# Filler matmuls on TensorE at several stages of the gated cross-attention and MoE kernel, with paced fillers before the expert phase

A Trainium2 kernel in raw Bass, reviewed for correctness before it was run.

## The reference

~~~python
import numpy as np
import jax
import jax.numpy as jnp
def _softmax(x, axis=-1):
    return jax.nn.softmax(x, axis=axis)
def _gelu(x):
    return jax.nn.gelu(x, approximate=True)
def _silu(x):
    return jax.nn.silu(x)
def _sigmoid(x):
    return jax.nn.sigmoid(x)
def _layernorm(x, axis=-1, eps=1e-05):
    m = jnp.mean(x, axis=axis, keepdims=True)
    v = jnp.var(x, axis=axis, keepdims=True)
    return (x - m) / jnp.sqrt(v + eps)
def _scatter_add(tgt, idx, src, axis=0):
    return tgt.at[idx].add(src)
def _segment_sum(src, seg, n):
    return jax.ops.segment_sum(src, seg, n)
kernel_name = 'mk_flamingo_gated_d1_seqx_r8_84c938'
def setup_inputs(seed: int=0):
    np.random.seed(seed)
    _w = jnp.asarray
    def _rec_inputs():
        import jax
        import jax.numpy as jnp
        _rk = jax.random.key(seed)
        x = -0.0002928 + 1 * jax.random.normal(jax.random.fold_in(_rk, 1), (32, 128, 128), jnp.float32)
        _lenS = 128 - jax.random.randint(jax.random.fold_in(_rk, 7), (32,), 0, max(1, 128 // 4) + 1, jnp.int32)
        _lenS2 = 128 - jax.random.randint(jax.random.fold_in(_rk, 8), (32,), 0, max(1, 128 // 4) + 1, jnp.int32)
        _ctx_1024P = jax.random.normal(jax.random.fold_in(_rk, 11), (32, 16, 128), jnp.float32)
        _ctx_1024c = jax.random.dirichlet(jax.random.fold_in(_rk, 511), 0.3 * jnp.ones((16,), jnp.float32), (32, 128))
        _ctx_1024t = jnp.einsum('bsk,bkd->bsd', _ctx_1024c, _ctx_1024P)
        _ctx_1024t = _ctx_1024t * jax.lax.rsqrt(jnp.mean(jnp.square(_ctx_1024t)) + 1e-12) * 0.953939
        ctx_1024 = -1.39393e-06 + 0.999914 * (_ctx_1024t + 0.3 * jax.random.normal(jax.random.fold_in(_rk, 611), (32, 128, 128), jnp.float32))
        _g = jax.random.normal(jax.random.fold_in(_rk, 9001), (2, 1), jnp.float32)
        _g = jnp.sign(_g) * jnp.maximum(jnp.abs(_g), 1.0) + (_g == 0) * 1.0
        g_xattn = _g[0]
        g_ffn = _g[1]
        return (x, ctx_1024, g_xattn, g_ffn)
    x, ctx_1024, g_xattn, g_ffn = _rec_inputs()
    def _L0_xattn_setup():
        import jax, jax.numpy as jnp
        import numpy as np
        DIM = 128
        HEADS = 16
        HEAD_DIM = DIM // HEADS
        SCALE = HEAD_DIM ** (-0.5)
        B, N, S = (2, 256, 256)
        def _slice_head(x, W_qkv, b_qkv, idx):
            b, l, _ = x.shape
            qkv = (x @ W_qkv + b_qkv).reshape(b, l, 3, HEADS, HEAD_DIM)
            return jnp.transpose(qkv[:, :, idx], (0, 2, 1, 3))
        key = jax.random.key(seed)
        ks = jax.random.split(key, 5)
        return {'query': jax.random.normal(ks[0], (B, N, DIM), dtype=jnp.float32), 'key': jax.random.normal(ks[1], (B, S, DIM), dtype=jnp.float32), 'value': jax.random.normal(ks[2], (B, S, DIM), dtype=jnp.float32), 'W_qkv': jax.random.normal(ks[3], (DIM, 3 * DIM), dtype=jnp.float32) * DIM ** (-0.5), 'b_qkv': jnp.zeros((3 * DIM,), dtype=jnp.float32), 'W_out': jax.random.normal(ks[4], (DIM, DIM), dtype=jnp.float32) * DIM ** (-0.5), 'b_out': jnp.zeros((DIM,), dtype=jnp.float32)}
    _L0_xattn_all = _L0_xattn_setup()
    _L0_xattn_in = {k: v for k, v in _L0_xattn_all.items() if k in ('W_qkv', 'b_qkv', 'W_out', 'b_out')}
    del _L0_xattn_all
    def _L0_ffn_setup():
        import jax, jax.numpy as jnp
        import numpy as np
        def _moe_forward(x, Wg, W1, b1, W2, b2):
            B, S, H = x.shape
            E = Wg.shape[1]
            tokens = x.reshape(-1, H)
            T = tokens.shape[0]
            C = -(-T // E)
            logits = tokens @ Wg
            gates = jax.nn.softmax(logits, axis=-1)
            idx = jnp.argmax(gates, axis=1)
            mask1 = jax.nn.one_hot(idx, E, dtype=gates.dtype)
            locations1 = jnp.cumsum(mask1, axis=0) - 1.0
            mask1 = mask1 * (locations1 < C).astype(gates.dtype)
            loc_s = jnp.sum(locations1 * mask1, axis=1).astype(jnp.int32)
            gates1 = jnp.sum(gates * mask1, axis=1)
            loc_oh = jax.nn.one_hot(loc_s, C, dtype=gates.dtype)
            dispatch = mask1[:, :, None] * loc_oh[:, None, :]
            combine = gates1[:, None, None] * dispatch
            expert_in = jnp.einsum('tec,th->ech', dispatch, tokens)
            hidden = jax.nn.relu(jnp.einsum('ech,ehf->ecf', expert_in, W1) + b1[:, None, :])
            expert_out = jnp.einsum('ecf,efh->ech', hidden, W2) + b2[:, None, :]
            out = jnp.einsum('tec,ech->th', combine, expert_out)
            return out.reshape(B, S, H)
        key = jax.random.key(seed)
        ks = jax.random.split(key, 6)
        B, S, H, F, E = (4, 256, 128, 512, 8)
        x = jax.random.normal(ks[0], (B, S, H), dtype=jnp.float32)
        Wg = jax.random.normal(ks[1], (H, E), dtype=jnp.float32) * (1.0 / np.sqrt(H))
        W1 = jax.random.normal(ks[2], (E, H, F), dtype=jnp.float32) * (1.0 / np.sqrt(H))
        b1 = jnp.zeros((E, F), dtype=jnp.float32)
        W2 = jax.random.normal(ks[3], (E, F, H), dtype=jnp.float32) * (1.0 / np.sqrt(F))
        b2 = jnp.zeros((E, H), dtype=jnp.float32)
        return {'x': x, 'Wg': Wg, 'W1': W1, 'b1': b1, 'W2': W2, 'b2': b2}
    _L0_ffn_all = _L0_ffn_setup()
    _L0_ffn_in = {k: v for k, v in _L0_ffn_all.items() if k in ('Wg', 'W1', 'b1', 'W2', 'b2')}
    del _L0_ffn_all
    return {'x': x, 'ctx_1024': ctx_1024, 'g_xattn': g_xattn, 'g_ffn': g_ffn, 'L0_xattn_W_qkv': _L0_xattn_in['W_qkv'], 'L0_xattn_b_qkv': _L0_xattn_in['b_qkv'], 'L0_xattn_W_out': _L0_xattn_in['W_out'], 'L0_xattn_b_out': _L0_xattn_in['b_out'], 'L0_ffn_Wg': _L0_ffn_in['Wg'], 'L0_ffn_W1': _L0_ffn_in['W1'], 'L0_ffn_b1': _L0_ffn_in['b1'], 'L0_ffn_W2': _L0_ffn_in['W2'], 'L0_ffn_b2': _L0_ffn_in['b2']}
def reference(x, ctx_1024, g_xattn, g_ffn, L0_xattn_W_qkv, L0_xattn_b_qkv, L0_xattn_W_out, L0_xattn_b_out, L0_ffn_Wg, L0_ffn_W1, L0_ffn_b1, L0_ffn_W2, L0_ffn_b2):
    import jax
    import jax.numpy as jnp
    def _L0_xattn_ref(query, key, value, W_qkv, b_qkv, W_out, b_out):
        import jax, jax.numpy as jnp
        import numpy as np
        DIM = 128
        HEADS = 16
        HEAD_DIM = DIM // HEADS
        SCALE = HEAD_DIM ** (-0.5)
        B, N, S = (2, 256, 256)
        def _slice_head(x, W_qkv, b_qkv, idx):
            b, l, _ = x.shape
            qkv = (x @ W_qkv + b_qkv).reshape(b, l, 3, HEADS, HEAD_DIM)
            return jnp.transpose(qkv[:, :, idx], (0, 2, 1, 3))
        q = _slice_head(query, W_qkv, b_qkv, 0)
        k = _slice_head(key, W_qkv, b_qkv, 1)
        v = _slice_head(value, W_qkv, b_qkv, 2)
        attn = jnp.einsum('bhnd,bhsd->bhns', q, k) * SCALE
        attn = jax.nn.softmax(attn, axis=-1)
        out = jnp.einsum('bhns,bhsd->bhnd', attn, v)
        out = jnp.transpose(out, (0, 2, 1, 3)).reshape(query.shape[0], query.shape[1], DIM)
        return out @ W_out + b_out
    def _L0_ffn_ref(x, Wg, W1, b1, W2, b2):
        import jax, jax.numpy as jnp
        import numpy as np
        def _moe_forward(x, Wg, W1, b1, W2, b2):
            B, S, H = x.shape
            E = Wg.shape[1]
            tokens = x.reshape(-1, H)
            T = tokens.shape[0]
            C = -(-T // E)
            logits = tokens @ Wg
            gates = jax.nn.softmax(logits, axis=-1)
            idx = jnp.argmax(gates, axis=1)
            mask1 = jax.nn.one_hot(idx, E, dtype=gates.dtype)
            locations1 = jnp.cumsum(mask1, axis=0) - 1.0
            mask1 = mask1 * (locations1 < C).astype(gates.dtype)
            loc_s = jnp.sum(locations1 * mask1, axis=1).astype(jnp.int32)
            gates1 = jnp.sum(gates * mask1, axis=1)
            loc_oh = jax.nn.one_hot(loc_s, C, dtype=gates.dtype)
            dispatch = mask1[:, :, None] * loc_oh[:, None, :]
            combine = gates1[:, None, None] * dispatch
            expert_in = jnp.einsum('tec,th->ech', dispatch, tokens)
            hidden = jax.nn.relu(jnp.einsum('ech,ehf->ecf', expert_in, W1) + b1[:, None, :])
            expert_out = jnp.einsum('ecf,efh->ech', hidden, W2) + b2[:, None, :]
            out = jnp.einsum('tec,ech->th', combine, expert_out)
            return out.reshape(B, S, H)
        return _moe_forward(x, Wg, W1, b1, W2, b2)
    x = x + jnp.tanh(g_xattn[0]) * _L0_xattn_ref(_layernorm(x, axis=-1), ctx_1024, ctx_1024, L0_xattn_W_qkv, L0_xattn_b_qkv, L0_xattn_W_out, L0_xattn_b_out)
    x = x + jnp.tanh(g_ffn[0]) * _L0_ffn_ref(_layernorm(x, axis=-1), L0_ffn_Wg, L0_ffn_W1, L0_ffn_b1, L0_ffn_W2, L0_ffn_b2)
    return x
_drawn_inputs = setup_inputs
def setup_inputs(seed=0):
    import zlib
    import numpy as np
    out = dict(_drawn_inputs(seed))
    spreads = {'L0_xattn_b_qkv': (0.0, 0.1),
     'L0_xattn_b_out': (0.0, 0.1),
     'L0_ffn_b1': (0.0, 0.36),
     'L0_ffn_b2': (0.0, 0.1)}
    factors = {}
    for name, (base, spread) in spreads.items():
        noise = np.random.default_rng([zlib.crc32(name.encode()), seed]).standard_normal(out[name].shape)
        drawn = base * np.exp(spread * noise) if base else spread * noise
        out[name] = jnp.asarray(drawn.astype(out[name].dtype))
    for name, factor in factors.items():
        out[name] = (out[name] * factor).astype(out[name].dtype)
    return out
~~~

## The kernel before

This version passed the check below.

Parts that the change does not touch are left out, as marked.

~~~python
import struct
from contextlib import ExitStack
import concourse.bass as bass
from concourse import mybir
F32 = mybir.dt.float32
BF16 = mybir.dt.bfloat16
U32 = mybir.dt.uint32
ALU = mybir.AluOpType
ACT = mybir.ActivationFunctionType
AX = mybir.AxisListType
P = 128
GB = 4
EPS = 1e-5
Q_PARTS = (0, 0, 0, 1, 1, 2)
K_PARTS = (0, 1, 2, 0, 1, 0)
REC = P + 4
ONES_B = struct.unpack("<f", struct.pack("<I", 0x3F803F80))[0]
def flamingo_kernel(nc, x, ctx_in, g_xattn, g_ffn, w_qkv, b_qkv, w_out, b_out, wg, w1, b1, w2, b2, consts, out):
    B, L, D = x.shape
    E, _, F = w1.shape
    T = B * L
    CAP = -(-T // E)
    DE = D + E
    GATE, CODE, MEAN, DEV, NORMED = DE - 2, DE - 1, DE, DE + 1, DE + 2
    HEADS = 16
    HD = D // HEADS
    HV = 32
    SCALE = float(HD) ** -0.5
    NG = B // GB
    LG = NG - 1
    GT = GB * L
    SLOTS = len(Q_PARTS)
    HALF = P // 2
    HH = HEADS // 2
    KR = HALF - 2
    FC = F // P
    ET = CAP // P
    NONE = 2 * T
    FIRST, LAST = -8, 4 * (NG - 1) + 11
    assert L == P and D == P and CAP == 4 * P and F == 4 * P and E == 8
    with ExitStack() as ctx:
        def sb(name, shape, dt=F32):
            return ctx.enter_context(nc.sbuf_tensor(name, shape, dt))
        def ps(name, banks=2):
            return ctx.enter_context(nc.psum_tensor(name, [P, banks, 512], F32))
        def sem(name):
            return ctx.enter_context(nc.semaphore(name))
        def sem2(name):
            return [sem(name + "0"), sem(name + "1")]
        rec_dram = nc.dram_tensor("rec_dram", (T, REC), F32).ap()
        S = ps("S")
        TS = ps("TS")
        O = ps("O", 1)
        M = ps("M", 1)
        X = ps("X")
# ... lines 56 to 184 left out
        def is_group(g):
            return 0 <= g < NG
        BATCH_TASKS = ("m", "at", "back", "oT")
        def x_tasks(c):
            j, g = c % GB, c // GB
            first = {1: ("v", g), 2: ("cT", g + 2), 3: ("k", g + 2)}.get(j)
            third = {0: ("xl", g), 1: ("pos", g - 2 if g - 2 < NG - 1 else None)}.get(j)
            if g + 2 == 0:
                first, third = (first, ("k", 0)) if j == 2 else (None if j == 3 else first, third)
            second = {2: ("xT", g + 2), 3: ("q", g + 2)}.get(j)
            bank0 = [("at", c - 5), second]
            bank1 = [first, third]
            bank2 = [("m", c - 1), ("back", c - 4), ("oT", c - 4)]
            ok = lambda t: t is not None and t[1] is not None and (is_batch(t[1]) if t[0] in BATCH_TASKS else is_group(t[1]))
            return [[t for t in bank if ok(t)] for bank in (bank0, bank1, bank2)]
        before = {}
        for bank in range(3):
            last = None
            for c in range(FIRST, LAST + 1):
                for t in x_tasks(c)[bank]:
                    before[t] = last
                    last = t
        emptied = {"v": a_v, "cT": a_cT, "k": a_kf, "xl": v_xl, "pos": v_pos, "xT": a_xT, "q": a_qf,
                   "m": v_m, "at": v_x1, "back": v_on, "oT": a_oT}
        m_out = M[0:HEADS, 0, 0:P]
        back_out = M[:, 0, 0:2 * L]
        oT_out = M[:, 0, 2 * L:3 * L]
        def o_out(n):
            return TS[:, 1, 0:2 * L] if n == B - 1 else O[:, 0, 0:2 * L]
        def back_of(n):
            return TS[:, 0, 0:2 * L] if n == B - 1 else back_out
        def oT_of(n):
            return TS[:, 1, 2 * L:3 * L] if n == B - 1 else oT_out
        def output_of(n):
            return S[:, 0, 0:DE] if n == B - 1 else X[:, 0, 0:DE]
        def shifted_out(n, u):
            return S if n == B - 1 and u == 1 else TS
        def bank_free(eng, name, idx):
            t = before[(name, idx)]
            if t is not None:
                eng.wait_ge(emptied[t[0]], t[1] + 1)
        def split(eng, ops, side, H):
# ... lines 227 to 237 left out
        ZEROED = 8
        def zeros_sent(p):
            return 16 * len(range(p, ZEROED, 3))
        ROUTE = 4
        def out_tile(e, h, i):
# ... lines 243 to 250 left out
        def _(sp):
# ... lines 252 to 255 left out
            for i in range(2):
                for a in range(2):
                    at = i * D + a * HALF
                    sp.dma_start(bqk[a * HALF:(a + 1) * HALF, i:i + 1],
                                 b_qkv[at:at + HALF].rearrange("(h d o) -> d h o", d=HD, o=1),
                                 allow_slow_non_contiguous=True).then_inc(s_bias, 16)
            sp.dma_start(x_sb[:, GB:2 * GB, 0:D], x_v[:, GB:2 * GB, :]).then_inc(x_in[1], 16)
            sp.dma_start(gains[:, 0:1], g_xattn.rearrange("(a n) -> a n", a=1).broadcast_to([P, 1])).then_inc(s_gain, 16)
            sp.dma_start(gains[:, 1:2], g_ffn.rearrange("(a n) -> a n", a=1).broadcast_to([P, 1])).then_inc(s_gain, 16)
            def load_w1(e):
                sp.dma_start(w1s[e % 2][:], w1[e]).then_inc(w1_in[e % 2], 16)
            def load_w2(e):
                sp.dma_start(w2s[e % 2][:], w2[e].rearrange("(f p) n -> p f n", p=P)).then_inc(w2_in[e % 2], 16)
# ... lines 269 to 275 left out
            def pack(H, lo, hi):
                if lo == 0:
                    if H < 3:
                        if H == 0:
                            sp.wait_ge(a_pad, 1)
                        else:
                            sp.wait_ge(g_pad, (1, 3)[H - 1])
                        sp.wait_ge(v_pad, min(H + 1, 2))
                    else:
                        sp.wait_ge(p_T, 4 * GB * (H - 2))
                for i in range(lo, hi):
                    side, s = pieces[i]
                    part = (K_PARTS if side == "k" else Q_PARTS)[s]
                    if H == 0 and side == "q" and part == 0:
                        continue
                    if i % SLOTS == 0:
                        sp.wait_ge(a_k if side == "k" else a_q, H + 1)
                    elif part == 1:
                        sp.wait_ge(k_rest if side == "k" else q_rest, H + 1)
                    elif part == 2:
                        sp.wait_ge(k_split if side == "k" else q_split, H + 1)
                    dst = (kp if side == "k" else qp)[H % 3][s:P:HD, :, :]
                    src = parts[side == "k"][H % 2][:, part, :]
                    sp.dma_start(dst, src).then_inc((k_in if side == "k" else q_in)[H % 3], 16)
            def step(c):
                j, g = c % GB, c // GB
                loads, stores = j == 0 and is_group(g + 2), j == 0 and is_group(g - 2)
                if is_batch(c - 1):
                    n, p = c - 1, (c - 1) % 2
                    G = n // GB
# ... lines 306 to 323 left out
                if c == -8:
                    late_loads()
                if j == 1 and 2 <= g + 3 < NG:
                    rows = slice((g + 3) * GB, (g + 4) * GB)
                    sp.dma_start(x_sb[:, rows, 0:D], x_v[:, rows, :]).then_inc(x_in[g + 3], 16)
                if c == B + 2:
# ... lines 330 to 332 left out
                    sp.dma_start(b1_all[:], b1.rearrange("e (f p) -> p e f", p=P),
                                 allow_slow_non_contiguous=True).then_inc(b12_in, 16)
                    sp.dma_start(b2_all[:], b2.rearrange("(a e) n -> a (e n)", a=1).broadcast_to([P, E * D])).then_inc(b12_in, 16)
            run_steps(step)
            def load_xe(e):
                sp.dma_start(xe[e % 3][:], rec_v[e]).then_inc(xe_in[e % 3], 16)
            for p in range(3):
                sp.wait_ge(sent[p], zeros_sent(p) + 16 * GB * len(range(p, NG, 3)))
            for e in range(3):
                load_xe(e)
            for e in range(2, E):
                sp.wait_ge(p_H, 4 * (e - 1))
                load_w1(e)
                if e < E - 1:
                    sp.wait_ge(p_eT, e - 1)
                    sp.wait_ge(v_code, e - 1)
                    sp.wait_ge(a_res, e - 1)
                    load_xe(e + 1)
                sp.wait_ge(p_Y, 2 * (e - 1))
                load_w2(e)
            for p in range(3):
                sp.wait_ge(x1_out[p], 16 * len(range(p, NG, 3)))
            for p in range(3):
                sp.wait_ge(fin_out[p], 16 * ET * len(range(p, E, 3)))
        @block.tensor
        def _(pe):
            def group_task(name, idx):
                bank_free(pe, name, idx)
                if name == "cT":
                    pe.wait_ge(c_in[idx % 2], 16 * (idx // 2) + 16)
                    if idx == 0:
                        pe.wait_ge(s_cst, 16)
                    for k in range(GB):
                        mm = nc.tensor.transpose(X[:, 1, k * L:(k + 1) * L], c_sb[idx % 2][:, k, :], ident)
                    mm.then_inc(p_cT, 1)
                elif name == "xT":
                    pe.wait_ge(a_xn, idx + 1)
                    for k in range(GB):
                        mm = nc.tensor.transpose(X[:, 0, k * L:(k + 1) * L], xn[:, k, :], ident)
                    mm.then_inc(p_xT, 1)
                elif name == "k":
                    pe.wait_ge(a_cT, idx + 1)
                    if idx == 0:
                        pe.wait_ge(s_vset, 1)
                    nc.tensor.matmul(X[:, 1, :], wk_dh[:], cT[idx % 2][:], start=True, stop=True).then_inc(p_k, 1)
                elif name == "q":
                    pe.wait_ge(a_xT, idx + 1)
                    nc.tensor.matmul(X[:, 0, :], wq_dh[:], xnT[idx % 2][:], start=True, stop=True).then_inc(p_q, 1)
                elif name == "v":
                    for k in range(GB):
                        mm = nc.tensor.matmul(X[:, 1, k * L:(k + 1) * L], cT[idx % 2][:, k * L:(k + 1) * L],
                                              wqkv[:, 2 * D:3 * D], start=True, stop=True)
                    mm.then_inc(p_v, 1)
                elif name == "xl":
                    if idx == 0:
                        pe.wait_ge(v_wgc, 1)
                    for k in range(GB):
                        mm = nc.tensor.matmul(X[:, 1, k * E:(k + 1) * E], xnT[idx % 2][:, k * L:(k + 1) * L], wg_c[:],
                                              start=True, stop=True)
                    mm.then_inc(p_xl, 1)
                elif name == "pos":
                    pe.wait_ge(v_mask, idx + 1)
                    if idx >= 1:
                        pe.wait_ge(g_seen, idx)
                    nc.tensor.matmul(X[:, 1, 0:GB * E], before_b[:], mask[:].rearrange("p k e -> p (k e)"), start=True, stop=False)
                    for k in range(GB - 1):
                        nc.tensor.matmul(X[:, 1, (k + 1) * E:GB * E], ones_b[:],
                                         mask[:, k:k + 1, :].broadcast_to([P, GB - 1 - k, E]), start=False, stop=False)
                    for k in range(GB):
                        mm = nc.tensor.matmul(X[:, 1, 0:GB * E], ones_b[:], seen[:, k:k + 1, :].broadcast_to([P, GB, E]),
                                              start=False, stop=(k == GB - 1))
                    mm.then_inc(p_pos, 1)
            def scores(n, u):
                b, t0 = n // GB % 3, (n % GB) * L
                if u == 0 and n % GB == 0:
                    pe.wait_ge(q_in[b], 16 * SLOTS * (n // GB // 3 + 1))
                    pe.wait_ge(k_in[b], 16 * SLOTS * (n // GB // 3 + 1))
                for a in range(2):
                    rows = slice(a * HALF, a * HALF + KR)
                    if 2 * n + u >= 1:
                        pe.wait_ge(v_red, 2 * (2 * n + u) - 1 + a)
                    for i in range(4):
                        h = 4 * u + i
                        mm = nc.tensor.matmul(S[:, a, i * L:(i + 1) * L], qp[b][rows, h, t0:t0 + L], kp[b][rows, h, t0:t0 + L],
                                              start=True, stop=True)
                    mm.then_inc(p_S, 1)
            def shifted(n, u):
                b, t0 = n // GB % 3, (n % GB) * L
                if u == 0:
                    pe.wait_ge(m_in[n % 2], 32 * (n // 2) + 32)
                for a in range(2):
                    rows = slice(a * HALF, (a + 1) * HALF)
                    if n == B - 1 and u == 1:
                        pe.wait_ge(v_red, 4 * B)
                    elif 2 * n + u >= 1:
                        pe.wait_ge(a_exp, 2 * (2 * n + u) - 1 + a)
                    for i in range(4):
                        h = 4 * u + i
                        mm = nc.tensor.matmul(shifted_out(n, u)[:, a, i * L:(i + 1) * L], kp[b][rows, h, t0:t0 + L], qp[b][rows, h, t0:t0 + L],
                                              start=True, stop=True)
                    mm.then_inc(p_T, 1)
            def values(n, u, a):
                G, k = n // GB, n % GB
                pe.wait_ge(a_exp, 2 * (2 * n + u) + a + 1)
                if u == 0 and a == 0:
                    if k == 0:
                        pe.wait_ge(a_v, G + 1)
                    if n == B - 1:
                        pe.wait_ge(a_exp, 4 * n + 2)
                    elif n >= 1:
                        pe.wait_ge(a_O, n)
                    else:
                        pe.wait_ge(v_wl, 1)
                for i in range(4):
                    h = 8 * a + 4 * u + i
                    mm = nc.tensor.matmul(o_out(n)[i * HV:(i + 1) * HV, u * L:(u + 1) * L], vals[G % 2][:, k, h, :],
                                          prob[n % 2][:, h * L:(h + 1) * L], start=(a == 0), stop=(a == 1))
                if u == 1 and a == 1:
                    mm.then_inc(p_O, 1)
            def unused(n):
                for _ in range(n):
                    nc.tensor.matmul(S[:, 1, 0:P], mean_w[:], mean_w[:], start=True, stop=True)
            def output(n):
                if n == B - 1:
                    pe.wait_ge(a_exp, 4 * n + 4)
                else:
                    bank_free(pe, "at", n)
                pe.wait_ge(a_oT, n + 1)
                nc.tensor.matmul(output_of(n), onT[n % 2][:], wout_g[:], start=True, stop=True).then_inc(p_at, 1)
            def back(n):
                if n == B - 1:
                    pe.wait_ge(a_exp, 4 * n + 1)
                else:
                    bank_free(pe, "back", n)
                pe.wait_ge(a_O, n + 1)
                for u in range(2):
                    mm = nc.tensor.transpose(back_of(n)[:, u * L:(u + 1) * L], oraw[n % 2][:, u * L:(u + 1) * L], ident)
                mm.then_inc(p_back, 1)
            def turned(n):
                if n == B - 1:
                    pe.wait_ge(a_O, n + 1)
                else:
                    bank_free(pe, "oT", n)
                pe.wait_ge(v_on, n + 1)
                nc.tensor.transpose(oT_of(n), on[n % 2][:], ident).then_inc(p_oT, 1)
            def drain():
                shifted(B - 1, 0)
                shifted(B - 1, 1)
                output(B - 4)
                back(B - 3)
                values(B - 2, 0, 0)
                values(B - 2, 0, 1)
                group_task("pos", LG - 1)
                values(B - 2, 1, 0)
                values(B - 2, 1, 1)
                values(B - 1, 0, 0)
                values(B - 1, 0, 1)
                values(B - 1, 1, 0)
                values(B - 1, 1, 1)
                turned(B - 3)
                back(B - 2)
                output(B - 3)
                back(B - 1)
                turned(B - 2)
                turned(B - 1)
                output(B - 2)
                output(B - 1)
            def step(c):
                if c > B:
                    if c == B + 1:
                        drain()
                    return
                todo = x_tasks(c)[:2][::-1 if c < 0 else 1]
                groups = [t for bank in todo for t in bank if t[0] not in BATCH_TASKS]
                j = c % GB
                at_q = {0: [t for t in groups if t[0] in ("v", "cT") or t[0] == "k" and j == 3], 1: [],
                        2: [t for t in groups if t[0] in ("xT", "q", "xl") or t[0] == "k" and j == 2],
                        3: [t for t in groups if t[0] == "pos"]}
                if c == -2:
                    at_q[0].append(("k", 1))
                if c == -1:
                    at_q[0].remove(("k", 1))
                    at_q[2].remove(("q", 1))
                if c == 0:
                    at_q[2].remove(("xl", 0))
                if c == 1:
                    at_q[0] = [("xl", 0)]
                    at_q[2].append(("q", 1))
                if c == 2:
                    at_q[0] = [("v", 0)]
                    at_q[2] = [("cT", 2), ("xT", 2)]
                if is_batch(c) and c > 0:
                    scores(c, 0)
                if is_batch(c - 2):
                    shifted(c - 2, 0)
                if is_batch(c - 1):
                    bank_free(pe, "m", c - 1)
                    pe.wait_ge(v_red, 4 * c)
                    nc.tensor.transpose(m_out, negm[(c - 1) % 2][:], ident).then_inc(p_m, 1)
                for t in at_q[0]:
                    group_task(t[0], t[1])
                    if t == ("cT", 0):
                        unused(4)
                if is_batch(c - 5):
                    output(c - 5)
                if is_batch(c - 3):
                    values(c - 3, 0, 0)
                    values(c - 3, 0, 1)
                if is_batch(c - 4):
                    back(c - 4)
                if is_batch(c):
                    scores(c, 1)
                if is_batch(c - 2):
                    shifted(c - 2, 1)
                for t in at_q[2]:
                    group_task(t[0], t[1])
                    if t == ("k", 0):
                        unused(7)
                if is_batch(c - 3):
                    values(c - 3, 1, 0)
                    values(c - 3, 1, 1)
                for t in at_q[3]:
                    group_task(t[0], t[1])
                if is_batch(c - 4):
                    turned(c - 4)
                if c == -6:
                    pe.wait_ge(s_wg, 16)
                    pe.wait_ge(g_mean, 1)
                    nc.tensor.matmul(O[:, 0, 0:E], mean_w[:], wg_sb[:], start=True, stop=True).then_inc(p_wm, 1)
                    unused(2)
                if c == -2:
                    pe.wait_ge(s_late, 48)
                    pe.wait_ge(v_wgc, 1)
                    nc.tensor.transpose(O[:, 0, 0:P], bv[:], ident).then_inc(p_bvT, 1)
                if c == -1:
                    scores(0, 0)
                    pe.wait_ge(s_vset, 3)
                    pe.wait_ge(v_bvT, 1)
                    nc.tensor.matmul(O[:, 0, P:2 * P], bvT[:], wout_g[:, 0:D], start=True, stop=True).then_inc(p_bvo, 1)
                if c == 1:
                    pe.wait_ge(v_bvo, 1)
                    nc.tensor.transpose(O[:, 0, 0:P], wout_g[:, 0:D], ident)
                    nc.tensor.transpose(O[:, 0, P:2 * P], bout_g[:, 0:D], ident).then_inc(p_wT, 1)
                if c == 2:
                    pe.wait_ge(v_wT, 1)
                    nc.tensor.matmul(O[:, 0, 0:E], outT[:, 0, :], wg_c[:], start=True, stop=True)
                    nc.tensor.matmul(O[:, 0, E:2 * E], outT[:, 1, :], wg_c[:], start=True, stop=True).then_inc(p_wl, 1)
            pe.wait_ge(g_mean, 1)
            unused(8)
            run_steps(step)
            def positions2():
                pe.wait_ge(v_mask2, 1)
                pe.wait_ge(v_pos, NG - 1)
                pe.wait_ge(g_seen, NG - 1)
                nc.tensor.matmul(X[:, 1, 0:GB * E], before_b[:], mask[:].rearrange("p k e -> p (k e)"), start=True, stop=False)
                for k in range(GB - 1):
                    nc.tensor.matmul(X[:, 1, (k + 1) * E:GB * E], ones_b[:],
                                     mask[:, k:k + 1, :].broadcast_to([P, GB - 1 - k, E]), start=False, stop=False)
                for k in range(GB):
                    mm = nc.tensor.matmul(X[:, 1, 0:GB * E], ones_b[:], seen[:, k:k + 1, :].broadcast_to([P, GB, E]),
# ... lines 593 to 595 left out
            def turn(e):
# ... lines 597 to 601 left out
                for t in range(ET):
                    mm = nc.tensor.transpose(S[:, e % 2, t * P:(t + 1) * P], xe[e % 3][:, t, 4:], ident)
                mm.then_inc(p_eT, 1)
            def hidden(e):
                pe.wait_ge(a_eT, e + 1)
                pe.wait_ge(w1_in[e % 2], 16 * (e // 2) + 16)
                for f in range(FC):
                    if e >= 1:
                        pe.wait_ge(a_H if f % 2 == 0 else v_H, 2 * (e - 1) + f // 2 + 1)
                    bank = (TS[:, 0, :], O[:, 0, :], TS[:, 1, :], M[:, 0, :])[f]
                    nc.tensor.matmul(bank, w1s[e % 2][:, f * P:(f + 1) * P], xeT[e % 2][:], start=True, stop=True).then_inc(p_H, 1)
            def outputs(e):
                pe.wait_ge(a_H, 2 * e + 2)
                pe.wait_ge(v_H, 2 * e + 2)
                pe.wait_ge(w2_in[e % 2], 16 * (e // 2) + 16)
                if e == E - 1:
                    pe.wait_ge(a_eT, E)
                for h in range(2):
                    if e >= 1:
                        pe.wait_ge(v_fin, 2 * (e - 1) + h + 1)
                    for i in range(ET // 2):
                        t = h * (ET // 2) + i
                        if e == E - 1 and i == 1:
                            mm.then_inc(p_Y, 1)
                        for f in range(FC):
                            mm = nc.tensor.matmul(out_tile(e, h, i), hid[e % 2][:, f, t * P:(t + 1) * P],
                                                  w2s[e % 2][:, f, :], start=(f == 0), stop=(f == FC - 1))
                    mm.then_inc(p_Y, 1)
            pe.wait_ge(w1_in[0], 16)
            pe.wait_ge(v_red, 4 * B)
            for _ in range(8):
                nc.tensor.matmul(S[:, 1, :], ident, w1s[0][:], start=True, stop=True)
            turn(0)
            hidden(0)
            turn(1)
            hidden(1)
            turn(2)
            outputs(0)
            hidden(2)
            for e in range(3, E):
                turn(e)
                outputs(e - 2)
                if e == E - 1:
                    outputs(e - 1)
                hidden(e)
            outputs(E - 1)
        @block.scalar
        def _(act):
            def proj(side, H):
                act.wait_ge((p_q, p_k)[side], H + 1)
                if H >= 1:
                    act.wait_ge((q_split, k_split)[side], H)
                bias = bq_s[:, 0:1] if side == 0 else bqk[:, 1:2]
                nc.scalar.activation(full[side][:], X[:, side, :], ACT.Identity, bias=bias,
                                     scale=(SCALE, 1.0)[side]).then_inc((a_qf, a_kf)[side], 1)
            def first_part(side, H):
# ... lines 658 to 670 left out
            def value_rows(G):
# ... lines 672 to 676 left out
                for a in range(2):
                    to = vals[G % 2][:, :, a * HH:(a + 1) * HH, a * (HV // 2):a * (HV // 2) + HD]
                    val = X[:, 1, :].rearrange("p (k h d) -> p k h d", k=GB, d=HD)[:, :, a * HH:(a + 1) * HH, :]
                    mm = nc.scalar.activation(to, val, ACT.Copy)
                mm.then_inc(a_v, 1)
            def exps(n, u, a):
# ... lines 683 to 685 left out
                first = (2 * a + u) * 4 * L
                nc.scalar.activation(prob[n % 2][:, first:first + 4 * L], shifted_out(n, u)[:, a, :], ACT.Exp).then_inc(a_exp, 1)
            def raw(n):
                act.wait_ge(p_O, n + 1)
# ... lines 690 to 697 left out
            def step(c):
# ... lines 699 to 715 left out
                if j == (2 if g + 2 >= 2 else 1) and is_group(g + 2):
                    H = g + 2
                    act.wait_ge(p_cT, H + 1)
                    if H >= 2:
                        act.wait_ge(p_v, H - 1)
                    nc.scalar.activation(cT[H % 2][:], X[:, 1, :], ACT.Copy).then_inc(a_cT, 1)
                if c == -6:
                    act.wait_ge(s_bias, 64)
                if j == (3 if g + 2 else 2) and is_group(g + 2):
                    proj(1, g + 2)
                    if g + 2 <= 1:
# ... lines 727 to 741 left out
                if j == 2 and is_group(g + 2):
                    H = g + 2
# ... lines 744 to 762 left out
                if c == B + 1:
                    gates(LG - 1)
                    raw(B - 2)
                if is_batch(c - 4):
# ... lines 767 to 773 left out
                elif c == -3:
                    normed1(1, (0, 1))
                if j == 1 and is_group(g - 2) and g - 2 < LG - 1:
                    gates(g - 2)
            nc.scalar.memzero(qp[0][:]).then_inc(a_pad, 1)
            run_steps(step)
            def normed2(ks):
                for k in ks:
                    nc.scalar.activation(rec[(NG - 1) % 3][:, k, NORMED:], rec[(NG - 1) % 3][:, k, 0:D], ACT.Identity,
                                         bias=nm2[:, k:k + 1], scale=rs2[:, 1, k:k + 1]).then_inc(a_xn2, 1)
            act.wait_ge(v_nm2, 1)
            normed2((0,))
            act.wait_ge(v_scaled, 1)
            nc.scalar.activation(lexp[:], ldif[:], ACT.Exp).then_inc(a_lexp2, 1)
            nc.scalar.activation(rec[(NG - 1) % 3][:, :, CODE], token_code[:, (NG - 1) * GB:], ACT.Copy).then_inc(a_code, 1)
            normed2(range(1, GB))
            def rows_again(e):
# ... lines 791 to 797 left out
            def expert(e):
# ... lines 799 to 807 left out
                for f in (0, 2):
                    act.wait_ge(p_H, 4 * e + f + 1)
                    if e >= 2 and f == 0:
                        act.wait_ge(p_Y, 2 * (e - 1))
                    nc.scalar.activation(hid[p][:, f, :], TS[:, f // 2, :], ACT.Relu, bias=b1_act[p][:, 0, f:f + 1]).then_inc(a_H, 1)
                if e < E - 1:
                    load_b1(e + 1)
# ... lines 815 to 821 left out
        def _(dve):
            V = nc.vector
            def fence(i):
                return V.tensor_reduce(fence_v[:, i:i + 1], ident[:, 0:4], AX.X, ALU.max)
            def top(n, u):
                if n >= 2 and u == 0:
                    dve.wait_ge(p_m, n - 1)
                for a in range(2):
                    dve.wait_ge(p_S, 2 * (2 * n + u) + a + 1)
                    first = a * HH + 4 * u
                    V.tensor_reduce(negm[n % 2][:, first:first + 4], S[:, a, :].rearrange("p (h k) -> p h k", k=L),
                                    AX.X, ALU.max, negate=True).then_inc(v_red, 1)
            def lower_part(n):
                dve.wait_ge(a_m, n + 1)
                V.tensor_tensor(mrow[n % 2][:, 1, :], m_out, mrow[n % 2][:, 0, :], ALU.subtract).then_inc(v_m, 1)
            def normalise(n, G):
# ... lines 838 to 843 left out
                if n >= 2:
                    dve.wait_ge(p_oT, n - 1)
                if G is not None:
                    moments2_ready(G)
                for a in range(2):
# ... lines 849 to 852 left out
            def residual(n):
# ... lines 854 to 856 left out
                if n % GB == 0 and G >= 3:
                    dve.wait_ge(sent[G % 3], zeros_sent(G % 3) + 16 * GB * (G // 3))
                    dve.wait_ge(x1_out[G % 3], 16 * (G // 3))
                V.tensor_tensor(row1, output_of(n), x_sb[:, n, :], ALU.add).then_inc(v_x1, 1)
# ... lines 861 to 918 left out
            PLACE = 3
# ... lines 920 to 992 left out
            def step(c):
# ... lines 994 to 1045 left out
                if c == -7:
                    dve.wait_ge(s_bias, 64)
                    V.tensor_scalar(bq_s[:], bqk[:, 0:1], SCALE, None, ALU.mult).then_inc(s_vset, 1)
            ones_in(0)
            dve.wait_ge(s_cst, 16)
            for c in range(FIRST, LAST + 1):
                if c == -4:
# ... lines 1053 to 1062 left out
                    V.tensor_scalar(wout_g[:, 0:D], wout[:], tg[:, 0:1], None, ALU.mult)
                    V.tensor_scalar(bout_g[:, 0:D], bout[:], tg[:, 0:1], None, ALU.mult).then_inc(s_vset, 1)
                step(c)
                if c == -1:
# ... lines 1067 to 1079 left out
            def relus(e):
                p = e % 2
                for f in (1, 3):
# ... lines 1083 to 1085 left out
                    if f == 1 and e < E - 1:
                        if e >= 1:
                            dve.wait_ge(v_H, 2 * e)
                        load_b1(e + 1)
                    V.tensor_scalar(hid[p][:, f, :], (O if f == 1 else M)[:, 0, :], b1_dve[p][:, 0, f:f + 1], 0.0, ALU.add, ALU.max).then_inc(v_H, 1)
            def load_b1(e):
                return V.tensor_copy(b1_dve[e % 2][:], b1_all[:, bass.ds(e, 1), :])
            def residual2(e):
                p = e % 3
                dve.wait_ge(xe_in[p], 16 * (e // 3) + 16)
                if e >= 3:
                    dve.wait_ge(fin_out[p], 64 * (e // 3))
                V.tensor_scalar(gate2[p][:], xe[p][:, :, 0], tg[:, 1:2], None, ALU.mult).then_inc(v_gate2, 1)
                V.tensor_scalar(tok[p][:], xe[p][:, :, 1], -1.0, float(NONE), ALU.mult, ALU.add).then_inc(v_code, 1)
                dve.wait_ge(v_gate2, e + 1)
# ... lines 1101 to 1136 left out
        def _(pool):
            G_ = nc.gpsimd
# ... lines 1139 to 1170 left out
            def norm2(G):
# ... lines 1172 to 1177 left out
                deviation(G)
                G_.tensor_tensor(to, rec[G % 3][:, :, 0:D], rec[G % 3][:, :, MEAN:MEAN + 1].broadcast_to(spread), ALU.subtract).then_inc(g_sub2, 1)
                pool.wait_ge(g_rs2, G + 1)
                pool.wait_ge(g_sub2, G + 1)
                G_.tensor_tensor(to, to, rs2[:, 1, :].unsqueeze(2).broadcast_to(spread), ALU.mult).then_inc(g_xn2, 1)
            def counted(G):
                pool.wait_ge(p_pos, G + 1)
# ... lines 1185 to 1187 left out
            def scatter(G, k):
                p = G % 3
                if k == 0 and G < NG - 1:
                    if G == 0:
                        for q in range(3):
                            pool.wait_ge(sent[q], zeros_sent(q))
                    pool.wait_ge(g_xn2, G + 1)
                    pool.wait_ge(g_dev, G + 1)
                    pool.wait_ge(v_slot, G + 1)
                    fence()
                G_.indirect_dma_start(rec_dram, bass.IndirectOffsetOnAxis(slot[p][:, k:k + 1], 0), rec[p][:, k, GATE:], None,
                                      bounds_check=T - 1, oob_is_err=False).then_inc(sent[p], 16)
            def step(c):
                j, g = c % GB, c // GB
# ... lines 1202 to 1218 left out
                if j == 2 and is_group(g):
                    H = g
# ... lines 1221 to 1231 left out
                if c == B + 1:
                    counted(LG - 1)
                    for k in range(GB):
                        scatter(LG - 1, k)
                    root(LG, rec[LG % 3][:, :, DEV], rs2, v_mv2, g_e2).then_inc(g_rs2, 1)
                    deviation(LG)
                elif c == B - 1:
# ... lines 1239 to 1242 left out
            def zero_records(i):
                pool.dma_start(rec_dram[i * (T // ZEROED):(i + 1) * (T // ZEROED), :].rearrange("(p a) c -> p a c", p=P),
                               zeros[:].unsqueeze(1).broadcast_to([P, T // P // ZEROED, REC])).then_inc(sent[i % 3], 16)
            G_.memset(mean_w[:], 1.0 / D).then_inc(g_mean, 1)
            G_.memset(pool_c[:, 0, :], EPS)
            G_.memset(pool_c[:, 2, :], -1.0)
# ... lines 1249 to 1262 left out
            pool.wait_ge(a_code, 1)
            pool.wait_ge(g_dev, NG)
            pool.wait_ge(g_fence, NG - 1)
            fence()
            for k in range(GB):
                pool.wait_ge(a_xn2, k + 1)
                scatter(NG - 1, k)
            def rows_known(e):
                pool.wait_ge(v_code, e + 1)
                pool.wait_ge(g_fence, NG + e)
                fence()
            def rows_out(e, h):
# ... lines 1275 to 1287 left out
            for p in range(3):
                pool.wait_ge(x1_out[p], 16 * len(range(p, NG, 3)))
            for e in range(E):
                for h in range(2):
                    rows_out(e, h)
_INS = ['x', 'ctx_1024', 'g_xattn', 'g_ffn', 'L0_xattn_W_qkv', 'L0_xattn_b_qkv', 'L0_xattn_W_out', 'L0_xattn_b_out',
        'L0_ffn_Wg', 'L0_ffn_W1', 'L0_ffn_b1', 'L0_ffn_W2', 'L0_ffn_b2']
def kernel(**inputs):
# ... lines 1296 to 1301 left out
    for name in _INS:
        a = _np.ascontiguousarray(inputs[name])
        arrays[f"in_{name}_dram"] = a
        args.append(nc.dram_tensor(f"in_{name}_dram", a.shape, _mybir.dt.from_np(a.dtype), kind="ExternalInput").ap())
    n_b, n_e, n_k = inputs['x'].shape[0], inputs['L0_ffn_Wg'].shape[1], GB
    tokens = _np.arange(n_b * P, dtype=_np.float32).reshape(n_b, P).T
    consts = _np.concatenate([_np.eye(P), _np.triu(_np.ones((P, P)), 1),
                              _np.tile(_np.arange(n_e), (P, n_k)), 2 * n_b * P - tokens], axis=1).astype(_np.float32)
    arrays["in_consts_dram"] = consts
    args.append(nc.dram_tensor("in_consts_dram", consts.shape, _mybir.dt.float32, kind="ExternalInput").ap())
    shape = tuple(inputs['x'].shape)
    args.append(nc.dram_tensor("out_0_dram", shape, _mybir.dt.float32, kind="ExternalOutput").ap())
# ... lines 1314 to 1317 left out
~~~

## The change

The change fills the spans in which TensorE would sit idle with matmuls whose results nobody reads, so that its activity-gated clock stays at full rate. `unused` gains a target argument, so each filler can go to a PSUM bank that is free at that point: S, TS or X. Before the expert phase, the fixed run of eight wide matmuls becomes six, followed by small bursts paced by the arrival of the last group's four scatters. Results are meant to stay the same, because every filled bank is overwritten with `start=True` before it is read.

~~~diff
--- before.py
+++ after.py
@@ -365,8 +365,10 @@
                     for k in range(GB):
                         mm = nc.tensor.transpose(X[:, 1, k * L:(k + 1) * L], c_sb[idx % 2][:, k, :], ident)
                     mm.then_inc(p_cT, 1)
                 elif name == "xT":
+                    if idx == 2:
+                        unused(3, X[:, 0, 0:P])
                     pe.wait_ge(a_xn, idx + 1)
                     for k in range(GB):
                         mm = nc.tensor.transpose(X[:, 0, k * L:(k + 1) * L], xn[:, k, :], ident)
                     mm.then_inc(p_xT, 1)
@@ -415,10 +417,15 @@
                         h = 4 * u + i
                         mm = nc.tensor.matmul(S[:, a, i * L:(i + 1) * L], qp[b][rows, h, t0:t0 + L], kp[b][rows, h, t0:t0 + L],
                                               start=True, stop=True)
                     mm.then_inc(p_S, 1)
+                    if n <= 1:
+                        unused(1, TS[:, 1, 0:P])
             def shifted(n, u):
                 b, t0 = n // GB % 3, (n % GB) * L
+                if n == GB and u == 0:
+                    pe.wait_ge(a_exp, 4 * n - 1)
+                    unused(4, TS[:, 0, 0:P])
                 if u == 0:
                     pe.wait_ge(m_in[n % 2], 32 * (n // 2) + 32)
                 for a in range(2):
                     rows = slice(a * HALF, (a + 1) * HALF)
@@ -448,11 +455,11 @@
                     mm = nc.tensor.matmul(o_out(n)[i * HV:(i + 1) * HV, u * L:(u + 1) * L], vals[G % 2][:, k, h, :],
                                           prob[n % 2][:, h * L:(h + 1) * L], start=(a == 0), stop=(a == 1))
                 if u == 1 and a == 1:
                     mm.then_inc(p_O, 1)
-            def unused(n):
+            def unused(n, to=None):
                 for _ in range(n):
-                    nc.tensor.matmul(S[:, 1, 0:P], mean_w[:], mean_w[:], start=True, stop=True)
+                    nc.tensor.matmul(S[:, 1, 0:P] if to is None else to, mean_w[:], mean_w[:], start=True, stop=True)
             def output(n):
                 if n == B - 1:
                     pe.wait_ge(a_exp, 4 * n + 4)
                 else:
@@ -496,8 +503,9 @@
                 turned(B - 2)
                 turned(B - 1)
                 output(B - 2)
                 output(B - 1)
+                unused(7)
             def step(c):
                 if c > B:
                     if c == B + 1:
                         drain()
@@ -532,8 +540,10 @@
                 for t in at_q[0]:
                     group_task(t[0], t[1])
                     if t == ("cT", 0):
                         unused(4)
+                    if t == ("cT", 1):
+                        unused(6)
                 if is_batch(c - 5):
                     output(c - 5)
                 if is_batch(c - 3):
                     values(c - 3, 0, 0)
@@ -564,8 +574,9 @@
                     pe.wait_ge(s_late, 48)
                     pe.wait_ge(v_wgc, 1)
                     nc.tensor.transpose(O[:, 0, 0:P], bv[:], ident).then_inc(p_bvT, 1)
                 if c == -1:
+                    unused(2, TS[:, 1, 0:P])
                     scores(0, 0)
                     pe.wait_ge(s_vset, 3)
                     pe.wait_ge(v_bvT, 1)
                     nc.tensor.matmul(O[:, 0, P:2 * P], bvT[:], wout_g[:, 0:D], start=True, stop=True).then_inc(p_bvo, 1)
@@ -628,10 +639,16 @@
                                                   w2s[e % 2][:, f, :], start=(f == 0), stop=(f == FC - 1))
                     mm.then_inc(p_Y, 1)
             pe.wait_ge(w1_in[0], 16)
             pe.wait_ge(v_red, 4 * B)
-            for _ in range(8):
-                nc.tensor.matmul(S[:, 1, :], ident, w1s[0][:], start=True, stop=True)
+            def unused_wide(n):
+                for _ in range(n):
+                    nc.tensor.matmul(S[:, 1, :], ident, w1s[0][:], start=True, stop=True)
+            unused_wide(6)
+            p = LG % 3
+            for k in range(GB):
+                pe.wait_ge(sent[p], zeros_sent(p) + 16 * GB * (len(range(p, NG, 3)) - 1) + 16 * (k + 1))
+                unused_wide(1 if k < GB - 1 else 3)
             turn(0)
             hidden(0)
             turn(1)
             hidden(1)
~~~

## The check

The check is the build for the chip, then a run in the instruction-level simulator with its race detector on. The run must end, and the outputs must be finite and agree with the reference within bounds. The ways it can end:

A. it passes
B. a data race: two accesses to the same memory (SBUF, PSUM or DRAM) that nothing orders, a PSUM bank conflict among them
C. a semaphore race: a wait that different increments can meet, or an increment or clear that is not ordered with a wait and can change what the wait sees
D. deadlock or hang: instructions wait on each other for ever, whether the build finds the cycle, the simulator stops, or the run times out
E. NaN or inf turns up in an output or on the way
F. wrong values: finite, but they differ from the reference by more than the check allows
G. a read of memory that was never written or still holds another tile's data, or an access out of bounds
H. the build refuses the kernel: no space, an operand or instruction that the hardware rules do not allow, or a check of the builder such as low-precision accumulation
I. the chip stops the program with an error

## The review, before the run

**PSUM targets, checked against readers**

- `unused(3, X[:, 0, 0:P])` for xT 2 comes after `bank_free`. The previous task in that bank is q 1, so PE has waited for `a_qf >= 2`. Safe.
- `unused(1, TS[:, 1, 0:P])` in `scores` for n <= 1 runs at c = -1, 0 and 1. The first `shifted` is at c = 2, so no `exps` reads TS yet, and later PE writes follow in program order. The two fillers at c = -1 are safe for the same reason.
- `shifted` with n = 4, u = 0 waits for `a_exp >= 15`. That is the count after `exps(3,1,0)`, the last reader of TS bank 0, and the same threshold the a = 0 pass uses. ACT may still be reading TS bank 1, which is another bank.
- `unused(6)` after cT 1 runs at c = -2. The first scores into S come at c = -1. Safe.
- `unused(7)` ends `drain` and writes S bank 1. For the last batch at u = 1 `shifted_out` is S, but `values(B-1,1,1)` has already waited for `a_exp >= 4B`, so ACT has finished. DVE may still read `output_of(B-1)`, but that is S bank 0.
- `unused_wide` writes S bank 1 after `v_red >= 4B`, as before. `turn(1)` writes that bank later on the same engine.

**Accumulation bits.** No filler with `start=True` lands in a bank with an open group. The groups in O, in X bank 1 ("pos") and in the expert outputs are elsewhere or closed.

**Operands.** `mean_w` is covered by the early `g_mean` wait. `w1s[0]` is covered by `w1_in[0] >= 16`, and its reload needs `p_H >= 4`, after these fillers. All values are finite.

**Deadlock.** The final `sent[1]` value needs Pool's last scatters, which depend on ACT and DVE work fed by PE work that appears earlier in program order. SP already waits for that total before loading `xe`, so `turn(0)` depended on it anyway. No new cycle is visible, though `positions2`'s call site is not shown.

**Least trusted: the waits on `sent[p]`**

With NG = 8, LG = 7 and p = 1. `zeros_sent(1)` is 48 and groups 1 and 4 add 128, so the base is 176. The new waits are 192, 208, 224 and 240. The maximum is 48 + 3·64 = 240, so the arithmetic is right and the run can end.

The trouble is what raises the semaphore from 176 to 240. Pool issues the last scatters with

`pool.wait_ge(a_xn2, k + 1)` / `scatter(NG - 1, k)`

and each does `.then_inc(sent[p], 16)` on the same semaphore. Pool never waits for one scatter to complete before issuing the next. The `a_xn2` wait orders only the issue, against ACT. Each `normed2` covers 128 columns, far shorter than a DMA's roughly 2 µs fixed cost, so all four can be in flight together.

The Trainium skill's DMA page says that completion is not FIFO per issuing engine. It also says that two in-flight DMAs sharing a semaphore can let a partial threshold pass on the wrong one's increments. So 192 can be met by any of the four scatters or by a mix, and 208 and 224 are equally ambiguous. Only 240 is a complete total.

No data depends on the partial waits, since the fillers read `ident` and `w1s[0]`. Values therefore cannot go wrong, but a detector that checks semaphores themselves will still object.

The visible older DMA waits take complete totals: `s_bias` 64, `s_late` 48, `m_in` 32 per batch, and SP's full `sent` total. Loads of x use one semaphore per group (`x_in[g + 3]`). The new loop breaks that habit. It passes only if the detector treats same-queue Pool DMAs as completing in order.

**Chances:** A 31%, B 4%, C 58%, D 3%, E 0.5%, F 1%, G 1%, H 1%, I 0.5%.

Forecast: C

## The result

The version failed with a semaphore race.

~~~text
SemaphoreRace: PE (I-3269) waits for semaphore $131 sent1 >= 192, which can be met by Pool (I-6398) (incremented it to 192) and also by Pool (I-6410) (incremented it to 240): on hardware the wait may pass after either.
~~~

## The repair

A later version passed the same check. Against the failing version:

~~~diff
--- before.py
+++ after.py
@@ -637,23 +637,21 @@
                         for f in range(FC):
                             mm = nc.tensor.matmul(out_tile(e, h, i), hid[e % 2][:, f, t * P:(t + 1) * P],
                                                   w2s[e % 2][:, f, :], start=(f == 0), stop=(f == FC - 1))
                     mm.then_inc(p_Y, 1)
             pe.wait_ge(w1_in[0], 16)
             pe.wait_ge(v_red, 4 * B)
             def unused_wide(n):
                 for _ in range(n):
                     nc.tensor.matmul(S[:, 1, :], ident, w1s[0][:], start=True, stop=True)
-            unused_wide(6)
-            p = LG % 3
-            for k in range(GB):
-                pe.wait_ge(sent[p], zeros_sent(p) + 16 * GB * (len(range(p, NG, 3)) - 1) + 16 * (k + 1))
-                unused_wide(1 if k < GB - 1 else 3)
+            unused_wide(10)
+            pe.wait_ge(sent[LG % 3], zeros_sent(LG % 3) + 16 * GB * len(range(LG % 3, NG, 3)))
+            unused_wide(3)
             turn(0)
             hidden(0)
             turn(1)
             hidden(1)
             turn(2)
             outputs(0)
             hidden(2)
             for e in range(3, E):
                 turn(e)
~~~

## Why

**Lines at fault.** The new loop puts three waits on partial counts of a semaphore while four DMAs may still be raising it:

`pe.wait_ge(sent[p], zeros_sent(p) + 16 * GB * (len(range(p, NG, 3)) - 1) + 16 * (k + 1))`

**The arithmetic.** With B = 32 and GB = 4, NG is 8, LG is 7 and `p` is 1. `zeros_sent(1)` is 16 · 3 = 48. `range(1, 8, 3)` holds groups 1, 4 and 7, so the two earlier groups add 16 · 4 · 2 = 128. The base is 176, and the four waits ask for 192, 208, 224 and 240. The message names a wait for `sent1 >= 192`, which is the wait of k = 0.

**What raises the count.** Pool's closing loop runs `pool.wait_ge(a_xn2, k + 1)` and `scatter(NG - 1, k)`. Every scatter ends in `.then_inc(sent[p], 16)` on the same semaphore. The `a_xn2` wait orders the issue of a scatter behind ACT's work. No line makes Pool wait for one scatter to land before it issues the next, so several can be in flight together.

In the simulated run I-6398 took the count to 192 and I-6410 took it to 240. Nothing orders those completions. If I-6410's increment came first, it would take 176 to 192 and release the wait in its place. That is the ambiguity the message states.

The base of 176 is itself settled. DVE's `residual` holds back a group's reuse of its `rec` slot with `dve.wait_ge(sent[G % 3], zeros_sent(G % 3) + 16 * GB * (G // 3))`, which is 48 + 128 = 176 for group 7. The doubt is therefore among the last four scatters only.

**The repair.** It deletes the loop and its waits at 192, 208 and 224. One wait remains:

`pe.wait_ge(sent[LG % 3], zeros_sent(LG % 3) + 16 * GB * len(range(LG % 3, NG, 3)))`

This is 48 + 192 = 240, the full total. It cannot be met until all four scatters have completed, in whatever order they do so. SP already waits for the same total before `load_xe`. The ambiguity is really gone, and the price is that the fillers are no longer paced scatter by scatter.

The filler counts, `unused_wide(10)` and `unused_wide(3)` in place of 6, 1, 1, 1 and 3, have nothing to do with the fault. The other fillers of the change (in `scores`, `shifted`, `drain`, before xT 2, after cT 1 and at c = -1) are untouched by the repair, and the repaired version passed with them in place.

**Not settled.** Only the wait at 192 was reported. The waits at 208 and 224 have the same form, but no run shows them flagged alone. The message names I-6410 rather than either scatter between, and nothing printed says why. Keeping the pacing with one semaphore per scatter would also fit the evidence (not run).

## On a chip

No wrong values should follow on a chip: between the partial waits PE only runs fillers that read `ident` and `w1s[0]` and write bank 1 of `S`, and the `xe` loads are held by SP's wait for the full total. The ambiguity itself is real there, since the Trainium skill's DMA page says a partial count of a semaphore shared by DMAs in flight does not tell which data has landed; here it could only shift the timing of the fillers. This rests on the code and that page; no chip run is shown.

## The review in hindsight

The review was right, in the letter and in the place. The deciding step was to go beyond "The maximum is 48 + 3·64 = 240, so the arithmetic is right and the run can end" and ask which instruction brings each increment. It then saw that Pool "never waits for one scatter to complete before issuing the next" and named 192 as a threshold any of the four could meet. It also kept apart harm to values and objection by a semaphore check.

Two steps were looser than they needed to be. It took 176 as the base without showing that groups 1 and 4 had completed before the last four scatters; the wait in `residual` shows it.

Its remark that "The visible older DMA waits take complete totals" is too broad as a rule. `w1_in[e % 2]` is waited on at a running count, with later loads still to come. That is safe because the reload waits on `p_H`, which PE raises after its own wait. The sharper test is whether an increment beyond those the count includes, and not ordered after them, can be in flight while the wait is pending.

## What to carry to other kernels

When a change adds a wait on an existing DMA semaphore, list every DMA that can be in flight on that semaphore while the wait is pending. If several can be in flight with none ordered after another's completion, a count that leaves some of them out is ambiguous, even when its arithmetic is correct. Waits that merely pace filler work are checked like any other, so wait for the complete total or give each DMA in flight its own semaphore.
